# DLRM tower kernel: separate semaphores for the two id broadcasts, PSUM banks of the z contraction split by head half, and their hand-over between PE and ACT

A Trainium2 kernel in raw Bass, reviewed for correctness before it was run.

## The reference

~~~python
import numpy as np
import jax
import jax.numpy as jnp
def _softmax(x, axis=-1):
    return jax.nn.softmax(x, axis=axis)
def _gelu(x):
    return jax.nn.gelu(x, approximate=True)
def _silu(x):
    return jax.nn.silu(x)
def _sigmoid(x):
    return jax.nn.sigmoid(x)
def _layernorm(x, axis=-1, eps=1e-05):
    m = jnp.mean(x, axis=axis, keepdims=True)
    v = jnp.var(x, axis=axis, keepdims=True)
    return (x - m) / jnp.sqrt(v + eps)
def _scatter_add(tgt, idx, src, axis=0):
    return tgt.at[idx].add(src)
def _segment_sum(src, seg, n):
    return jax.ops.segment_sum(src, seg, n)
kernel_name = 'mk_dlrm_tower_d1_rec_r8_2d8ee4'
def setup_inputs(seed: int=0):
    np.random.seed(seed)
    _w = jnp.asarray
    def _rec_inputs():
        import jax
        import jax.numpy as jnp
        _tk = jax.random.key(seed)
        dense_ctx = jax.random.normal(jax.random.fold_in(_tk, 190), (2048, 16), jnp.float32)
        ids = jnp.stack([jax.random.randint(jax.random.fold_in(_tk, 200 + f), (2048,), 0, v, jnp.int32) for f, v in enumerate([12500, 1250, 1250, 125000, 1000, 1250, 12500, 1000, 12500, 125000, 1000, 12500, 1250, 1000, 125000, 1000])], axis=1)
        tbl_0 = 0.05 * jax.random.normal(jax.random.fold_in(_tk, 500 + 0), (12500, 16), jnp.float32)
        tbl_1 = 0.05 * jax.random.normal(jax.random.fold_in(_tk, 500 + 1), (1250, 16), jnp.float32)
        tbl_2 = 0.05 * jax.random.normal(jax.random.fold_in(_tk, 500 + 2), (1250, 16), jnp.float32)
        tbl_3 = 0.05 * jax.random.normal(jax.random.fold_in(_tk, 500 + 3), (125000, 16), jnp.float32)
        tbl_4 = 0.05 * jax.random.normal(jax.random.fold_in(_tk, 500 + 4), (1000, 16), jnp.float32)
        tbl_5 = 0.05 * jax.random.normal(jax.random.fold_in(_tk, 500 + 5), (1250, 16), jnp.float32)
        tbl_6 = 0.05 * jax.random.normal(jax.random.fold_in(_tk, 500 + 6), (12500, 16), jnp.float32)
        tbl_7 = 0.05 * jax.random.normal(jax.random.fold_in(_tk, 500 + 7), (1000, 16), jnp.float32)
        tbl_8 = 0.05 * jax.random.normal(jax.random.fold_in(_tk, 500 + 8), (12500, 16), jnp.float32)
        tbl_9 = 0.05 * jax.random.normal(jax.random.fold_in(_tk, 500 + 9), (125000, 16), jnp.float32)
        tbl_10 = 0.05 * jax.random.normal(jax.random.fold_in(_tk, 500 + 10), (1000, 16), jnp.float32)
        tbl_11 = 0.05 * jax.random.normal(jax.random.fold_in(_tk, 500 + 11), (12500, 16), jnp.float32)
        tbl_12 = 0.05 * jax.random.normal(jax.random.fold_in(_tk, 500 + 12), (1250, 16), jnp.float32)
        tbl_13 = 0.05 * jax.random.normal(jax.random.fold_in(_tk, 500 + 13), (1000, 16), jnp.float32)
        tbl_14 = 0.05 * jax.random.normal(jax.random.fold_in(_tk, 500 + 14), (125000, 16), jnp.float32)
        tbl_15 = 0.05 * jax.random.normal(jax.random.fold_in(_tk, 500 + 15), (1000, 16), jnp.float32)
        _rk = jax.random.fold_in(_tk, 7)
        r_x0 = -0.000233584 + 0.999828 * jax.random.normal(jax.random.fold_in(_rk, 101), (2048, 39, 16), jnp.float32)
        W_top1 = 0.0606339 * jax.random.normal(jax.random.fold_in(_tk, 801), (272, 512), jnp.float32)
        W_top2 = 0.0441942 * jax.random.normal(jax.random.fold_in(_tk, 802), (512, 256), jnp.float32)
        W_top3 = 0.0625 * jax.random.normal(jax.random.fold_in(_tk, 803), (256, 1), jnp.float32)
        b_top1 = jnp.zeros((512,), jnp.float32)
        b_top2 = jnp.zeros((256,), jnp.float32)
        return (dense_ctx, ids, tbl_0, tbl_1, tbl_2, tbl_3, tbl_4, tbl_5, tbl_6, tbl_7, tbl_8, tbl_9, tbl_10, tbl_11, tbl_12, tbl_13, tbl_14, tbl_15, r_x0, W_top1, b_top1, W_top2, b_top2, W_top3)
    dense_ctx, ids, tbl_0, tbl_1, tbl_2, tbl_3, tbl_4, tbl_5, tbl_6, tbl_7, tbl_8, tbl_9, tbl_10, tbl_11, tbl_12, tbl_13, tbl_14, tbl_15, r_x0, W_top1, b_top1, W_top2, b_top2, W_top3 = _rec_inputs()
    def _L0_rec_setup():
        import jax, jax.numpy as jnp
        import numpy as np
        B, S, F, D, K = (1024, 16, 39, 16, 16)
        key = jax.random.key(seed)
        k1, k2, k3, k4, k5 = jax.random.split(key, 5)
        xl = jax.random.normal(k1, (B, S, D), dtype=jnp.float32)
        x0 = jax.random.normal(k2, (B, F, D), dtype=jnp.float32)
        w = jnp.broadcast_to(jnp.eye(D, dtype=jnp.float32), (K, D, D)) + 0.02 * jax.random.normal(k3, (K, D, D), dtype=jnp.float32)
        alpha = jnp.ones((S * F, K), dtype=jnp.float32) + 0.02 * jax.random.normal(k4, (S * F, K), dtype=jnp.float32)
        hv = jnp.ones((K, D, 1), dtype=jnp.float32) + 0.02 * jax.random.normal(k5, (K, D, 1), dtype=jnp.float32)
        return {'xl': xl, 'x0': x0, 'w': w, 'alpha': alpha, 'hv': hv}
    _L0_rec_all = _L0_rec_setup()
    _L0_rec_in = {k: v for k, v in _L0_rec_all.items() if k in ('w', 'alpha', 'hv')}
    del _L0_rec_all
    return {'dense_ctx': dense_ctx, 'ids': ids, 'tbl_0': tbl_0, 'tbl_1': tbl_1, 'tbl_2': tbl_2, 'tbl_3': tbl_3, 'tbl_4': tbl_4, 'tbl_5': tbl_5, 'tbl_6': tbl_6, 'tbl_7': tbl_7, 'tbl_8': tbl_8, 'tbl_9': tbl_9, 'tbl_10': tbl_10, 'tbl_11': tbl_11, 'tbl_12': tbl_12, 'tbl_13': tbl_13, 'tbl_14': tbl_14, 'tbl_15': tbl_15, 'r_x0': r_x0, 'W_top1': W_top1, 'b_top1': b_top1, 'W_top2': W_top2, 'b_top2': b_top2, 'W_top3': W_top3, 'L0_rec_w': _L0_rec_in['w'], 'L0_rec_alpha': _L0_rec_in['alpha'], 'L0_rec_hv': _L0_rec_in['hv']}
def reference(dense_ctx, ids, tbl_0, tbl_1, tbl_2, tbl_3, tbl_4, tbl_5, tbl_6, tbl_7, tbl_8, tbl_9, tbl_10, tbl_11, tbl_12, tbl_13, tbl_14, tbl_15, r_x0, W_top1, b_top1, W_top2, b_top2, W_top3, L0_rec_w, L0_rec_alpha, L0_rec_hv):
    import jax
    import jax.numpy as jnp
    def _L0_rec_ref(xl, x0, w, alpha, hv):
        import jax, jax.numpy as jnp
        import numpy as np
        B, S, F, D, K = (1024, 16, 39, 16, 16)
        b, s, d = xl.shape
        f = x0.shape[1]
        A = jnp.repeat(x0, s, axis=1)
        Bm = jnp.repeat(xl, f, axis=2).reshape(b, s * f, d)
        out = jnp.einsum('bnh,bnd,nk,khd,kd->bkh', A, Bm, alpha, w, hv[..., 0])
        return out
    e = jnp.stack([tbl_0[ids[:, 0]], tbl_1[ids[:, 1]], tbl_2[ids[:, 2]], tbl_3[ids[:, 3]], tbl_4[ids[:, 4]], tbl_5[ids[:, 5]], tbl_6[ids[:, 6]], tbl_7[ids[:, 7]], tbl_8[ids[:, 8]], tbl_9[ids[:, 9]], tbl_10[ids[:, 10]], tbl_11[ids[:, 11]], tbl_12[ids[:, 12]], tbl_13[ids[:, 13]], tbl_14[ids[:, 14]], tbl_15[ids[:, 15]]], axis=1)
    z = _L0_rec_ref(e, r_x0, L0_rec_w, L0_rec_alpha, L0_rec_hv)
    z = z.reshape(z.shape[0], -1)
    h = jnp.concatenate([z, dense_ctx], axis=1)
    h = jnp.maximum(h @ W_top1 + b_top1, 0.0)
    h = jnp.maximum(h @ W_top2 + b_top2, 0.0)
    y = h @ W_top3
    return y
_drawn_inputs = setup_inputs
def setup_inputs(seed=0):
    import zlib
    import numpy as np
    out = dict(_drawn_inputs(seed))
    spreads = {'b_top1': (0.0, 0.1), 'b_top2': (0.0, 0.1)}
    factors = {}
    for name, (base, spread) in spreads.items():
        noise = np.random.default_rng([zlib.crc32(name.encode()), seed]).standard_normal(out[name].shape)
        drawn = base * np.exp(spread * noise) if base else spread * noise
        out[name] = jnp.asarray(drawn.astype(out[name].dtype))
    for name, factor in factors.items():
        out[name] = (out[name] * factor).astype(out[name].dtype)
    return out
~~~

## The kernel before

This version failed with a semaphore race:

~~~text
SemaphoreRace: DVE (I-851) waits for semaphore $105 in_ids_b >= 16, which can be met by SP (I-61) (incremented it to 16) and also by SP (I-70) (incremented it to 32): on hardware the wait may pass after either.
~~~

~~~python
from contextlib import ExitStack
import concourse.bass as bass
from concourse import mybir
B, F, S, D, K = 2048, 39, 16, 16, 16
P = 128
BT = 4
CH = BT * P
NCH = B // CH
FT = (F + 7) // 8
HP = D // 2
QH = HP // 2
HB = CH // 2
UNITS = 2 * FT
CW = 8
ZW = 2 * K
X_SLOTS = 5
VOCAB = [12500, 1250, 1250, 125000, 1000, 1250, 12500, 1000, 12500, 125000, 1000, 12500, 1250, 1000, 125000, 1000]
TP = 125
NEW = [[0, 1, 2, 3], [4, 5, 6], [7, 8, 9], [10, 11, 12, 13], [14, 15]]
HOT_FIRST = [[1], [4, 5], [7], [10, 12, 13], [15]]
HOT_LATER = [[1], [4, 5], [7], [10, 13], [15]]
HOT = sum(HOT_LATER, []) + [f for f in sum(HOT_FIRST, []) if f not in sum(HOT_LATER, [])]
N_LATER = len(sum(HOT_LATER, []))
N_HOT = len(HOT)
KT = {f: VOCAB[f] // TP for f in HOT}
KT_AT = {f: sum(KT[g] for g in HOT[:n]) for n, f in enumerate(HOT)}
KT_ALL = sum(KT.values())
H1, H2 = 512, 256
def _windows():
    found = []
    for ft in range(FT):
        fs = range(8 * ft, min(8 * ft + 8, F))
        found.append(next((base, inner) for base in range(S * D) for inner in range(4, 9)
                          if all(0 <= 256 * f // F - (base + 13 * (f % 8 // 2) + inner * (f % 2))
                                 and (256 * f + 255) // F - (base + 13 * (f % 8 // 2) + inner * (f % 2)) < CW
                                 for f in fs)))
    return found
WINDOWS = _windows()
def window_start(f):
    base, inner = WINDOWS[f // 8]
    return base + 13 * (f % 8 // 2) + inner * (f % 2)
AT_IDENT, AT_H_MASK, AT_K_MASK = 0, P, 3 * P
N_CONSTS = 3 * P + K
EC = max(window_start(f) for f in range(8 * FT)) + CW
TABLES_0 = {-1: [(0, 0), (0, 1)], 0: [(0, 2)], 1: [(0, 3)], 2: [(0, 4)], 3: [(1, 0)], 4: [(1, 1)], 5: [(1, 2)],
            6: [(1, 3)], 7: [(1, 4)]}
WINS_0 = {-1: [(0, 0)], 0: [(0, 1)], 1: [(0, 2)], 2: [(0, 3)], 3: [(0, 4)], 5: [(1, 0)], 6: [(1, 1)], 7: [(1, 2)],
          8: [(1, 3)], 9: [(1, 4)]}
TABLES_N = {0: [(1, 0)], 2: [(1, 1)], 4: [(1, 2)], 6: [(1, 3)], 7: [(1, 4)]}
WINS_N = {5: [(1, 0)], 6: [(1, 1)], 7: [(1, 2)], 8: [(1, 3)], 9: [(1, 4)]}
TOWER_STEPS = [[("layer1", 0), ("layer1", 1)], [("layer1", 2), ("layer1", 3)], [("layer2", 0)], [("layer2", 1)],
               [("layer3", 0)]]
def _sequence():
    tables, wins = [], []
    for slot in range(-1, UNITS):
        for c, g in TABLES_0.get(slot, []):
            tables += [(c, f, slot) for f in (HOT_LATER if c else HOT_FIRST)[g]]
        wins += WINS_0.get(slot, [])
    return tables, wins
SEQ_TABLES, SEQ_WINS = _sequence()
def program(nc, t):
    fp32, bf16, fp16, i32 = mybir.dt.float32, mybir.dt.bfloat16, mybir.dt.float16, mybir.dt.int32
    ALU, ACT = mybir.AluOpType, mybir.ActivationFunctionType
    AX = mybir.AxisListType
    ctx = ExitStack()
    with ctx:
        def sb(name, shape, dt):
            return ctx.enter_context(nc.sbuf_tensor(name, shape, dt))
        def sem(name):
            return ctx.enter_context(nc.semaphore(name))
        banks = [ctx.enter_context(nc.psum_tensor(f"bank{n}", [P, 512], fp32)) for n in range(8)]
        z_bank, o_bank, v_bank, w_bank = banks[0:2], banks[2:4], banks[4], banks[5:8]
        consts = sb("consts", [P, N_CONSTS], fp32)
        ident = consts[:, AT_IDENT:AT_IDENT + P]
        h_mask = consts[:, AT_H_MASK:AT_H_MASK + 2 * P]
        k_mask = consts[:, AT_K_MASK:AT_K_MASK + K]
        row_no = sb("row_no", [P, KT_ALL], fp32)
        alpha = sb("alpha", [P, FT, K], fp32)
        alpha_r = sb("alpha_r", [P, 2, FT, K], fp32)
        alpha_p = sb("alpha_p", [P, FT, 3, K], bf16)
        w_hv = sb("w_hv", [P, 2, D + 1], fp32)
        v_dk = sb("v_dk", [P, 2, D], fp32)
        v_diag = sb("v_diag", [P, 2, 2 * P], fp32)
        m_w = sb("m_w", [P, FT, 2 * P], fp32)
        table = sb("table", [TP, KT_ALL, D], fp32)
        parts = sb("parts", [TP, KT_ALL, 3, D], bf16)
        ids_all = sb("ids_all", [P, B // P, S], i32)
        ids_now = sb("ids_now", [P, BT, S], i32)
        ids_flat = sb("ids_flat", [P, S * B // P], i32)
        ids_half = sb("ids_half", [P, S * B // P], fp16)
        ids_b = sb("ids_b", [TP, N_LATER, B - CH], fp16)
        ids_b0 = sb("ids_b0", [TP, N_HOT, CH], fp16)
        onehot = sb("onehot", [TP, 2, max(KT.values()), CH], bf16)
        e = sb("e", [P, BT, EC], fp32)
        e_cols = sb("e_cols", [P, BT, FT * P], fp32)
        e_win = sb("e_win", [P, FT, CH], fp32)
        x0 = sb("x0", [P, X_SLOTS, HP * HB], fp32)
        prod = sb("prod", [P, 2, HP * HB], fp32)
        tower = sb("tower", [P, FT * D // 4 * P + FT * P], fp32)
        h1 = tower[:, 0:4 * HB].rearrange("p (a c) -> p a c", a=H1 // P)
        h2 = tower[:, 4 * HB:6 * HB].rearrange("p (a c) -> p a c", a=H2 // P)
        z_t = tower[:, 6 * HB:8 * HB].rearrange("p (a c) -> p a c", a=2)
        n_win = FT * D // 2 * P
        windows_c = tower[:, 0:n_win // 2].bitcast(bf16).rearrange("p (g d c) -> p g d c", g=FT, d=D // 2)
        ab = tower[:, n_win // 2:n_win // 2 + FT * P].rearrange("p (g c) -> p g c", g=FT)
        rest_1 = sb("rest_1", [TP, 2, KT[HOT[0]], D], fp32)
        spare = x0[:, 3:5, :].rearrange("p a c -> p (a c)")
        n_rest = (KT_ALL - KT[HOT[0]]) * D
        rest = [spare[0:TP, n * n_rest:(n + 1) * n_rest].rearrange("p (k d) -> p k d", d=D) for n in range(2)]
        ab_t = spare[:, 2 * n_rest:2 * n_rest + FT * 2 * P].rearrange("p (g a c) -> p g a c", g=FT, a=2)
        w1_ctx = sb("w1_ctx", [D, H1 + B], fp32)
        w1_z = sb("w1_z", [P, 2, H1], fp32)
        w2 = sb("w2", [P, H1 // P, H2], fp32)
        b_w3 = sb("b_w3", [P, (H1 + 2 * H2) // P], fp32)
        b1, b2, w3 = b_w3[:, 0:H1 // P], b_w3[:, H1 // P:(H1 + H2) // P], b_w3[:, (H1 + H2) // P:]
        y_row = sb("y_row", [1, HB], fp32)
        in_ids = sem("in_ids")
        in_ids_flat = sem("in_ids_flat")
        ids_stored = sem("ids_stored")
        in_ids_b0 = [sem(f"in_ids_b0_{n}") for n in range(2)]
        in_ids_b = sem("in_ids_b")
        in_row_no = sem("in_row_no")
        in_small = sem("in_small")
        in_alpha = sem("in_alpha")
        in_win = sem("in_win")
        in_table_1 = sem("in_table_1")
        in_tables = sem("in_tables")
        in_tower = sem("in_tower")
        in_x0 = [sem(f"in_x0_{slot}") for slot in range(X_SLOTS)]
        gathered = [sem(f"gathered_{g}") for g in range(FT)]
        y_stored = sem("y_stored")
        ids_cast = sem("ids_cast")
        padded = sem("padded")
        v_made = sem("v_made")
        v_spread = sem("v_spread")
        alpha_split = sem("alpha_split")
        alpha_rest = sem("alpha_rest")
        ab_summed = sem("ab_summed")
        ab_kept = sem("ab_kept")
        ab_turned = sem("ab_turned")
        ab_t_kept = sem("ab_t_kept")
        m_summed = sem("m_summed")
        m_kept = sem("m_kept")
        split_1 = sem("split_1")
        rest_1_made = sem("rest_1_made")
        split = sem("split")
        rest_made = sem("rest_made")
        ids_copied = sem("ids_copied")
        gathers_begun = sem("gathers_begun")
        hot_made = sem("hot_made")
        hot_used = sem("hot_used")
        rows_kept = sem("rows_kept")
        e_spread = sem("e_spread")
        win_turned = sem("win_turned")
        win_kept = sem("win_kept")
        prod_made = sem("prod_made")
        z_summed = sem("z_summed")
        z_kept = sem("z_kept")
        h1_summed = sem("h1_summed")
        h1_made = sem("h1_made")
        h2_summed = sem("h2_summed")
        h2_made = sem("h2_made")
        y_summed = sem("y_summed")
        y_kept = sem("y_kept")
        N_SMALL_LOADS, N_TOWER_LOADS = 2, 4
        HEAD = KT[HOT[0]]
        def place_table(i, first, c, f):
            if first:
                return [s[:2] for s in SEQ_TABLES].index((c, f))
            return i * N_LATER + (len(SEQ_TABLES) - N_LATER + sum(HOT_LATER, []).index(f))
        def place_window(i, first, c, ft):
            if first:
                return SEQ_WINS.index((c, ft))
            return i * FT + (len(SEQ_WINS) - FT + ft)
        def hot_tables(i, first, slot):
            return [(c, f) for c, g in (TABLES_0 if first else TABLES_N).get(slot, [])
                    for f in (HOT_FIRST if c == 0 else HOT_LATER)[g]]
        def windows_of(first, slot):
            return (WINS_0 if first else WINS_N).get(slot, [])
        def spreads_that_read(i, first, ft):
            return place_window(i, first, 0, min(ft + 1, FT - 1)) + 1 if first else \
                (i - 1) * FT + (len(SEQ_WINS) - FT + min(ft + 1, FT - 1)) + 1
        def place_slot(first, c, f):
            return place_table(0, True, c, f) % 2 if first else sum(HOT_LATER, []).index(f) % 2
        def hot_free(i, first, c, f):
            if first:
                return place_table(0, True, c, f) - 1
            n = sum(HOT_LATER, []).index(f)
            return i * N_LATER + (len(SEQ_TABLES) - N_LATER + max(n - 1, 0))
        def group_of(f):
            return next(g for g in range(FT) if f in NEW[g])
        ab_bank = w_bank + o_bank
        turned_bank = [v_bank, z_bank[0], z_bank[1], w_bank[0], w_bank[1]]
        m_bank = [w_bank[2], w_bank[0], w_bank[1]]
        block = ctx.enter_context(nc.Block())
        @block.sync
        def _(sp):
            def load_x0(unit, slot):
                sp.dma_start(x0[:, slot, :], t["x0"][bass.ds(unit * 2 * CW, 2 * CW), :].unsqueeze(1).to_broadcast(
                    [2 * CW, CW, HP * HB])).then_inc(in_x0[slot], 16)
            def ids_to_all(out, fields, rows):
                return sp.dma_start(out, t["ids_half"][fields, rows].unsqueeze(0).to_broadcast(
                    [TP, fields.stop - fields.start, rows.stop - rows.start]))
            sp.dma_start(ids_flat[:], t["ids_t"].rearrange("f (a b) -> (f a) b", b=S * B // P)).then_inc(in_ids_flat, 16)
            sp.dma_start(windows_c, t["windows_c"].bitcast(bf16)).then_inc(in_win, 16)
            sp.dma_start(ids_all[:], t["ids"].rearrange("(t p) f -> p t f", p=P)).then_inc(in_ids, 16)
            sp.wait_ge(ids_stored, 16)
            ids_to_all(ids_b0[:, 0:1, :], slice(0, 1), slice(0, CH)).then_inc(in_ids_b0[0], 16)
            load_x0(0, 0)
            ids_to_all(ids_b0[:, 1:, :], slice(1, N_HOT), slice(0, CH)).then_inc(in_ids_b0[1], 16)
            for unit in range(1, 3):
                load_x0(unit, unit)
            ids_to_all(ids_b[:, :, 0:CH], slice(0, N_LATER), slice(CH, 2 * CH)).then_inc(in_ids_b, 16)
            sp.wait_ge(split, 3)
            sp.wait_ge(m_summed, (FT + 1) // 2)
            for unit in range(3, X_SLOTS):
                load_x0(unit, unit)
            sp.dma_start(w1_z[:], t["w1_z"].rearrange("(a p) n -> p a n", p=P)).then_inc(in_tower, 16)
            sp.dma_start(w1_ctx[:], t["w1_ctx"]).then_inc(in_tower, 16)
            sp.dma_start(b_w3[:], t["b_w3"]).then_inc(in_tower, 16)
            sp.dma_start(w2[:], t["w2"].rearrange("(a p) n -> p a n", p=P)).then_inc(in_tower, 16)
            ids_to_all(ids_b[:, :, CH:], slice(0, N_LATER), slice(2 * CH, B)).then_inc(in_ids_b, 16)
            def reload_x0(i, u):
                sp.wait_ge(prod_made, i * UNITS + u + 1)
                load_x0(i * UNITS + u + X_SLOTS, u % X_SLOTS)
            with sp.Fori(0, NCH - 1) as i:
                for u in range(UNITS):
                    reload_x0(i, u)
            for u in range(UNITS - X_SLOTS):
                reload_x0(NCH - 1, u)
        @block.gpsimd
        def _(pool):
            def gathers(g, hot):
                for f in NEW[g]:
                    if f not in hot:
                        for bt in range(BT):
                            nc.gpsimd.indirect_dma_start(
                                out=e[:, bt, f * D:(f + 1) * D], out_offset=None, in_=t[f"tbl_{f}"][:, :],
                                in_offset=bass.IndirectOffsetOnAxis(ap=ids_now[:, bt, f:f + 1], axis=0)
                            ).then_inc(gathered[g], 16)
            def per_chunk(g):
                return 16 * BT * (len(NEW[g]) - len(HOT_LATER[g]))
            def in_first(g):
                return 16 * BT * (len(NEW[g]) - len(HOT_FIRST[g]))
            pool.wait_ge(in_ids, 16)
            nc.gpsimd.tensor_copy(ids_now[:], ids_all[:, 0:BT, :]).then_inc(ids_copied, 1)
            pool.wait_ge(ids_copied, 1)
            for g in range(FT):
                gathers(g, HOT_FIRST[g])
            def chunk_gathers(c, second):
                for g in range(FT):
                    fields = slice(NEW[g][0], NEW[g][-1] + 1)
                    pool.wait_ge(gathered[g], (c - 1) * per_chunk(g) + in_first(g))
                    pool.sem_inc(gathers_begun, 1)
                    nc.gpsimd.tensor_copy(ids_now[:, :, fields], ids_all[:, bass.ds(c * BT, BT), fields]).then_inc(ids_copied, 1)
                    pool.wait_ge(e_spread, spreads_that_read(c - 1, second, g))
                    pool.sem_inc(gathers_begun, 1)
                    pool.wait_ge(ids_copied, (c - 1) * FT + g + 2)
                    pool.sem_inc(gathers_begun, 1)
                    gathers(g, HOT_LATER[g])
            chunk_gathers(1, True)
            with pool.Fori(2, NCH) as c:
                chunk_gathers(c, False)
        @block.vector
        def _(dve):
            def make_hot(i, first, c, f):
                at = place_table(i, first, c, f)
                slot = place_slot(first, c, f)
                if not first or at >= 2:
                    dve.wait_ge(hot_used, hot_free(i, first, c, f))
                n = HOT.index(f)
                if first and c == 0:
                    dve.wait_ge(in_ids_b0[min(n, 1)], 16)
                    ids = ids_b0[:, n, :]
                else:
                    dve.wait_ge(in_ids_b, 16 if first else 32)
                    ids = ids_b[:, n, bass.ds(i * CH, CH)]
                for k in range(KT[f]):
                    last = nc.vector.tensor_scalar(onehot[:, slot, k, :], ids, row_no[0:TP, KT_AT[f] + k:KT_AT[f] + k + 1],
                                                   None, ALU.is_equal)
                last.then_inc(hot_made, 1)
            def keep_rows(i, first, c, f):
                dve.wait_ge(hot_used, place_table(i, first, c, f) + 1)
                if not (first and c == 0):
                    dve.wait_ge(e_spread, spreads_that_read(i, first, group_of(f)))
                parts_ps = o_bank[place_slot(first, c, f)][:, 0:BT * 3 * D].rearrange("p (b s d) -> p b d s", b=BT, s=3)
                nc.vector.tensor_reduce(e[:, :, f * D:(f + 1) * D], parts_ps, AX.X, ALU.add).then_inc(rows_kept, 1)
            dve.wait_ge(in_ids_flat, 16)
            nc.vector.tensor_scalar(ids_half[:], ids_flat[:], 2048.0, None, ALU.min).then_inc(ids_cast, 1)
            nc.vector.memset(e[:, :, S * D:], 0.0).then_inc(padded, 1)
            dve.wait_ge(in_alpha, 16)
            for n in range(3):
                src = alpha[:] if n == 0 else alpha_r[:, n - 1, :, :]
                if n > 0:
                    dve.wait_ge(alpha_rest, n)
                nc.vector.tensor_copy(alpha_p[:, :, n, :], src).then_inc(alpha_split, 1)
                if n < 2:
                    dve.wait_ge(alpha_split, n + 1)
                    nc.vector.tensor_tensor(alpha_r[:, n, :, :], src, alpha_p[:, :, n, :], ALU.subtract).then_inc(alpha_rest, 1)
            dve.wait_ge(in_small, 16 * N_SMALL_LOADS)
            for a in range(2):
                last = nc.vector.tensor_scalar(v_dk[:, a, :], w_hv[:, a, 0:D], w_hv[:, a, D:D + 1], None, ALU.mult)
            last.then_inc(v_made, 1)
            dve.wait_ge(v_made, 1)
            for a in range(2):
                last = nc.vector.tensor_tensor(
                    v_diag[:, a, :].rearrange("p (g k h) -> p g k h", g=HP, k=K),
                    v_dk[:, a, :].rearrange("p (g h) -> p g h", g=HP).unsqueeze(2).to_broadcast([P, HP, K, 2]),
                    k_mask.unsqueeze(1).unsqueeze(3).to_broadcast([P, HP, K, 2]), ALU.mult)
            last.then_inc(v_spread, 1)
            dve.wait_ge(in_table_1, 16)
            for n in range(3):
                src = table[:, 0:HEAD, :] if n == 0 else rest_1[:, n - 1, :, :]
                if n > 0:
                    dve.wait_ge(rest_1_made, n)
                nc.vector.tensor_copy(parts[:, 0:HEAD, n, :], src).then_inc(split_1, 1)
                if n < 2:
                    dve.wait_ge(split_1, n + 1)
                    nc.vector.tensor_tensor(rest_1[:, n, :, :], src, parts[:, 0:HEAD, n, :], ALU.subtract).then_inc(rest_1_made, 1)
            for ft in range(FT):
                dve.wait_ge(ab_summed, ft + 1)
                nc.vector.tensor_reduce(ab[:, ft, :].rearrange("p (d k) -> p d k", k=K),
                                        ab_bank[ft][:, 0:D // 2 * 3 * K].rearrange("p (d s k) -> p d k s", s=3, k=K),
                                        AX.X, ALU.add).then_inc(ab_kept, 1)
            dve.wait_ge(in_row_no, 16)
            def make_rest(n):
                dve.wait_ge(split, n + 1)
                if n == 1:
                    dve.wait_ge(rest_made, 1)
                nc.vector.tensor_tensor(rest[n], table[:, HEAD:, :] if n == 0 else rest[0], parts[:, HEAD:, n, :],
                                        ALU.subtract).then_inc(rest_made, 1)
            pending = []
            def keep_pending(i, first, keep_if):
                for item in [x for x in pending if keep_if(x)]:
                    pending.remove(item)
                    keep_rows(i, first, item[1], item[2])
            def make_tables(i, first, slot):
                for c, f in hot_tables(i, first, slot):
                    if first:
                        place = place_table(0, True, c, f)
                        keep_pending(i, first, lambda x: x[0] <= place - 2)
                    else:
                        place = sum(HOT_LATER, []).index(f)
                    make_hot(i, first, c, f)
                    pending.append((place, c, f, slot))
            def cut_m(n):
                dve.wait_ge(m_summed, n + 1)
                groups = min(2, FT - 2 * n)
                nc.vector.tensor_tensor(m_w[:, 2 * n:2 * n + groups, :],
                                        m_bank[n][:, 0:groups * 2 * P].rearrange("p (a c) -> p a c", a=groups),
                                        h_mask.unsqueeze(1).to_broadcast([P, groups, 2 * P]), ALU.mult).then_inc(m_kept, 1)
            make_rest(0)
            head = hot_tables(0, True, -1)
            make_hot(0, True, *head[0])
            make_rest(1)
            cut_m(0)
            keep_rows(0, True, *head[0])
            for c, f in head[1:]:
                make_hot(0, True, c, f)
                pending.append((place_table(0, True, c, f), c, f, -1))
            cut_m(1)
            cut_m(2)
            def chunk_units(i, first, more):
                for u in range(UNITS):
                    ft = u % FT
                    dve.wait_ge(in_x0[u % X_SLOTS], i * 32 + 16 * (u // X_SLOTS + 1))
                    if u < FT:
                        dve.wait_ge(win_kept, place_window(i, True, 0, ft) + 1 if first
                                    else (i - 1) * FT + (len(SEQ_WINS) - FT + ft) + 1)
                    if not first or u >= 2:
                        dve.wait_ge(z_summed, i * UNITS + u - 1)
                    nc.vector.tensor_tensor(
                        prod[:, u % 2, :].rearrange("p (q b) -> p q b", q=HP),
                        x0[:, u % X_SLOTS, :].rearrange("p (q b) -> p q b", q=HP),
                        e_win[:, ft, u // FT * HB:(u // FT + 1) * HB].unsqueeze(1).to_broadcast([P, HP, HB]),
                        ALU.mult).then_inc(prod_made, 1)
                    if more:
                        make_tables(i, first, u)
                        keep_pending(i, first, lambda x: x[3] < u)
                if more:
                    keep_pending(i, first, lambda x: True)
            chunk_units(0, True, True)
            with dve.Fori(1, NCH - 1) as i:
                chunk_units(i, False, True)
            chunk_units(NCH - 1, False, False)
        @block.scalar
        def _(act):
            act.dma_start(alpha[:], t["alpha"].rearrange("(g p) k -> p g k", p=P)).then_inc(in_alpha, 16)
            act.wait_ge(ids_cast, 1)
            act.dma_start(t["ids_half"].rearrange("f (a b) -> (f a) b", b=S * B // P), ids_half[:]).then_inc(ids_stored, 16)
            act.dma_start(consts[:], t["consts"]).then_inc(in_small, 16)
            act.dma_start(w_hv[:], t["w_hv"].rearrange("(a p) h -> p a h", p=P)).then_inc(in_small, 16)
            def load_table(f):
                return act.dma_start(table[:, KT_AT[f]:KT_AT[f] + KT[f], :], t[f"tbl_{f}"].rearrange("(p k) d -> p k d", p=TP))
            load_table(HOT[0]).then_inc(in_table_1, 16)
            act.dma_start(row_no[:], t["row_no"]).then_inc(in_row_no, 16)
            for f in HOT[1:]:
                load_table(f).then_inc(in_tables, 16)
            act.wait_ge(in_tables, 16 * (N_HOT - 1))
            nc.scalar.copy(parts[:, HEAD:, 0, :], table[:, HEAD:, :]).then_inc(split, 1)
            for ft in range(FT):
                act.wait_ge(ab_turned, ft + 1)
                src = turned_bank[ft][:, 0:2 * CW * CW].rearrange("p (m c) -> p m c", c=CW)
                nc.scalar.copy(ab_t[:, ft, :, :].rearrange("p s (f h c) -> p (s f) h c", h=2, c=CW),
                               src.unsqueeze(2).to_broadcast([P, 2 * 8, 2, CW])).then_inc(ab_t_kept, 1)
            for n in range(2):
                act.wait_ge(rest_made, n + 1)
                nc.scalar.copy(parts[:, HEAD:, n + 1, :], rest[n]).then_inc(split, 1)
            def spread_e(i, first, c, ft):
                hot = (HOT_FIRST if first and c == 0 else HOT_LATER)[ft]
                act.wait_ge(rows_kept, place_table(i, first, c, hot[-1]) + 1)
                begun = BT * (len(NEW[ft]) - len(HOT_FIRST[ft]))
                if not (first and c == 0):
                    begun = (i + 1) * (BT * (len(NEW[ft]) - len(HOT_LATER[ft]))) + begun
                act.wait_ge(gathered[ft], begun * 16)
                if first and c == 0:
                    act.wait_ge(padded, 1)
                else:
                    act.wait_ge(win_turned, place_window(0, True, 0, ft) + 1 if first
                                else (i - 1) * FT + (len(SEQ_WINS) - FT + ft) + 1)
                base, inner = WINDOWS[ft]
                for lo in range(2):
                    for bt in range(BT):
                        src = bass.AP(e, bt * EC + base + inner * lo, [[BT * EC, P], [13, 4], [0, 2], [1, CW]])
                        dst = bass.AP(e_cols, bt * FT * P + ft * P + 2 * CW * lo,
                                      [[BT * FT * P, P], [4 * CW, 4], [CW, 2], [1, CW]])
                        last = nc.scalar.copy(dst, src)
                last.then_inc(e_spread, 1)
            def keep_windows(i, first, c, ft):
                act.wait_ge(win_turned, place_window(i, first, c, ft) + 1)
                if not (first and c == 0):
                    act.wait_ge(prod_made, i * UNITS + FT + ft + 1)
                nc.scalar.copy(e_win[:, ft, :], v_bank[:]).then_inc(win_kept, 1)
            spread_e(0, True, 0, 0)
            keep_windows(0, True, 0, 0)
            def tower_step(n, step):
                layer, m = step
                if layer == "layer1":
                    act.wait_ge(h1_summed, n * (H1 // P) + m + 1)
                    nc.scalar.activation(h1[:, m, :], w_bank[m % 3][:, 0:HB], ACT.Relu, bias=b1[:, m:m + 1]).then_inc(h1_made, 1)
                elif layer == "layer2":
                    act.wait_ge(h2_summed, n * (H2 // P) + m + 1)
                    nc.scalar.activation(h2[:, m, :], w_bank[m + 1][:, 0:HB], ACT.Relu, bias=b2[:, m:m + 1]).then_inc(h2_made, 1)
                else:
                    act.wait_ge(y_summed, n + 1)
                    nc.scalar.copy(y_row[:], w_bank[0][0:1, 0:HB]).then_inc(y_kept, 1)
                    act.wait_ge(y_kept, n + 1)
                    act.dma_start(t["out"][bass.ds(n, 1), :], y_row[:]).then_inc(y_stored, 16)
            def chunk_rest(i, first, more):
                def windows(slot):
                    for c, ft in (windows_of(first, slot) if more else []):
                        spread_e(i, first, c, ft)
                        keep_windows(i, first, c, ft)
                for u in range(UNITS):
                    windows(u)
                    half, step = divmod(u, FT)
                    now = 2 * i + half
                    if u >= FT or not first:
                        if step == FT - 1 and not (first and half == 1):
                            act.wait_ge(y_stored, (now - 1) * 16)
                        for piece in TOWER_STEPS[step]:
                            tower_step(now - 1, piece)
                    if step == FT - 1:
                        act.wait_ge(z_summed, i * UNITS + u + 1)
                        nc.scalar.copy(z_t[:].rearrange("p a c -> p (a c)"), z_bank[half][:]).then_inc(z_kept, 1)
            chunk_rest(0, True, True)
            with act.Fori(1, NCH - 1) as i:
                chunk_rest(i, False, True)
            chunk_rest(NCH - 1, False, False)
            act.wait_ge(y_stored, 16 * (2 * NCH - 1))
            for piece in sum(TOWER_STEPS, []):
                tower_step(2 * NCH - 1, piece)
            act.wait_ge(y_stored, 16 * 2 * NCH)
        @block.tensor
        def _(pe):
            def table_rows(i, tables, first):
                for c, f in tables:
                    at = place_table(i, first, c, f)
                    pe.wait_ge(hot_made, at + 1)
                    if not first or at >= 2:
                        pe.wait_ge(rows_kept, hot_free(i, first, c, f))
                    half = place_slot(first, c, f)
                    for bt in range(BT):
                        for k in range(KT[f]):
                            last = nc.tensor.matmul(o_bank[half][:, bt * 3 * D:(bt + 1) * 3 * D],
                                                    onehot[:, half, k, bt * P:(bt + 1) * P],
                                                    parts[:, KT_AT[f] + k, :, :].rearrange("p s d -> p (s d)"),
                                                    start=k == 0, stop=k == KT[f] - 1)
                    last.then_inc(hot_used, 1)
            def turn_windows(i, first, slot):
                for c, ft in windows_of(first, slot):
                    at = place_window(i, first, c, ft)
                    pe.wait_ge(e_spread, at + 1)
                    if not first or at >= 1:
                        pe.wait_ge(win_kept, at)
                    for bt in range(BT):
                        last = nc.tensor.transpose(v_bank[:, bt * P:(bt + 1) * P], e_cols[:, bt, ft * P:(ft + 1) * P], ident)
                    last.then_inc(win_turned, 1)
            pe.wait_ge(alpha_split, 3)
            pe.wait_ge(in_win, 16)
            for ft in range(FT):
                for d in range(D // 2):
                    last = nc.tensor.matmul(ab_bank[ft][:, d * 3 * K:(d + 1) * 3 * K], windows_c[:, ft, d, :],
                                            alpha_p[:, ft, :, :].rearrange("p s k -> p (s k)"), start=True, stop=True)
                last.then_inc(ab_summed, 1)
            pe.wait_ge(in_small, 16 * N_SMALL_LOADS)
            for ft in range(FT):
                pe.wait_ge(ab_kept, ft + 1)
                nc.tensor.transpose(turned_bank[ft][:, 0:P], ab[:, ft, :], ident).then_inc(ab_turned, 1)
            pe.wait_ge(v_spread, 1)
            def sum_m(n):
                for ft in range(2 * n, min(2 * n + 2, FT)):
                    pe.wait_ge(ab_t_kept, min(ft + 2, FT))
                    at = ft % 2 * 2 * P
                    for a in range(2):
                        last = nc.tensor.matmul(m_bank[n][:, at:at + 2 * P], ab_t[:, ft, a, :], v_diag[:, a, :],
                                                start=a == 0, stop=a == 1)
                last.then_inc(m_summed, 1)
            sum_m(0)
            pe.wait_ge(split_1, 3)
            head = hot_tables(0, True, -1)
            table_rows(0, head[:1], True)
            turn_windows(0, True, -1)
            sum_m(1)
            sum_m(2)
            pe.wait_ge(split, 3)
            table_rows(0, head[1:], True)
            pe.wait_ge(m_kept, (FT + 1) // 2)
            def contract(i, u):
                half, ft = divmod(u, FT)
                pe.wait_ge(prod_made, i * UNITS + u + 1)
                for hp in range(HP):
                    a, q = divmod(hp, QH)
                    last = nc.tensor.matmul(z_bank[half][q * ZW:(q + 1) * ZW, a * HB:(a + 1) * HB],
                                            m_w[:, ft, hp * ZW:(hp + 1) * ZW], prod[:, u % 2, hp * HB:(hp + 1) * HB],
                                            start=ft == 0 and a == 0, stop=ft == FT - 1)
                last.then_inc(z_summed, 1)
            def tower_step(n, step):
                layer, m = step
                if layer == "layer1":
                    if m == 0:
                        pe.wait_ge(z_kept, n + 1)
                    if m == 3:
                        pe.wait_ge(h1_made, n * (H1 // P) + 1)
                    out = w_bank[m % 3][:, 0:HB]
                    for k in range(2):
                        nc.tensor.matmul(out, w1_z[:, k, m * P:(m + 1) * P], z_t[:, k, :], start=k == 0, stop=False)
                    nc.tensor.matmul(out, w1_ctx[:, m * P:(m + 1) * P], w1_ctx[:, bass.ds(H1 + n * HB, HB)],
                                     start=False, stop=True).then_inc(h1_summed, 1)
                elif layer == "layer2":
                    for k in range(H1 // P):
                        if m == 0:
                            pe.wait_ge(h1_made, n * (H1 // P) + max(k, 2) + 1)
                        last = nc.tensor.matmul(w_bank[m + 1][:, 0:HB], w2[:, k, m * P:(m + 1) * P], h1[:, k, :],
                                                start=k == 0, stop=k == H1 // P - 1)
                    last.then_inc(h2_summed, 1)
                else:
                    for k in range(H2 // P):
                        pe.wait_ge(h2_made, n * (H2 // P) + k + 1)
                        last = nc.tensor.matmul(w_bank[0][0:1, 0:HB], w3[:, k:k + 1], h2[:, k, :],
                                                start=k == 0, stop=k == H2 // P - 1)
                    last.then_inc(y_summed, 1)
            def chunk_all(i, first, more):
                for u in range(UNITS):
                    half, step = divmod(u, FT)
                    if not first and step == 0:
                        pe.wait_ge(z_kept, 2 * i + half - 1)
                    contract(i, u)
                    if more:
                        if first:
                            turn_windows(i, first, u)
                        table_rows(i, hot_tables(i, first, u), first)
                        if not first:
                            turn_windows(i, first, u)
                    if u >= FT or not first:
                        if first and u == FT:
                            pe.wait_ge(in_tower, 16 * N_TOWER_LOADS)
                        for piece in TOWER_STEPS[step]:
                            tower_step(2 * i + half - 1, piece)
            chunk_all(0, True, True)
            with pe.Fori(1, NCH - 1) as i:
                chunk_all(i, False, True)
            chunk_all(NCH - 1, False, False)
            for piece in sum(TOWER_STEPS, []):
                tower_step(2 * NCH - 1, piece)
def _constants():
    import numpy as np
    part = np.arange(P)
    windows_c = np.zeros((P, FT, D // 2, 2, 8, CW), np.uint16)
    for f in range(F):
        for g in range(256):
            j, d = divmod(g, D)
            windows_c[(f % 8) * 16 + j, f // 8, d // 2, d % 2, f % 8, (256 * f + g) // F - window_start(f)] = 0x3F80
    h_mask = ((part[:, None] // CW) % 2 == np.arange(2 * P)[None, :] % 2).astype(np.float32)
    k_mask = (part[:, None] % K == np.arange(K)[None, :]).astype(np.float32)
    row_no = np.concatenate([part[:, None] * KT[f] + np.arange(KT[f])[None, :] for f in HOT], axis=1).astype(np.float32)
    return {"windows_c": windows_c.reshape(P, FT, D // 2, P), "row_no": row_no,
            "consts": np.concatenate([np.eye(P, dtype=np.float32), h_mask, k_mask], axis=1)}
def kernel(**inputs):
    import numpy as np
    import concourse.bacc as bacc
    from concourse.bass_utils import run_bass_kernel_spmd
    a = {name: np.asarray(value) for name, value in inputs.items()}
    w1 = a["W_top1"]
    x0 = np.concatenate([a["r_x0"], np.zeros((B, 8 * FT - F, D), np.float32)], axis=1)
    x0 = x0.reshape(2 * NCH, HB, FT, 8, HP, 2).transpose(0, 2, 3, 5, 4, 1)
    arrays = _constants()
    arrays.update({f"tbl_{f}": a[f"tbl_{f}"] for f in range(S)})
    arrays.update({
        "ids": a["ids"], "ids_t": a["ids"].T[HOT + [f for f in range(S) if f not in HOT]],
        "x0": x0.reshape(NCH * UNITS * 2 * CW, HP * HB),
        "alpha": np.concatenate([a["L0_rec_alpha"], np.zeros((P * FT - S * F, K), np.float32)]),
        "w_hv": np.concatenate([a["L0_rec_w"].transpose(2, 0, 1), a["L0_rec_hv"].transpose(1, 0, 2)], axis=2)
                .reshape(D // 2, 2, K, D + 1).transpose(1, 0, 2, 3).reshape(D * K, D + 1),
        "w1_z": w1[0:K * D].reshape(K, HP, 2, H1).transpose(1, 0, 2, 3).reshape(K * D, H1),
        "w1_ctx": np.concatenate([w1[K * D:], a["dense_ctx"].T], axis=1), "w2": a["W_top2"],
        "b_w3": np.concatenate([a["b_top1"].reshape(H1 // P, P), a["b_top2"].reshape(H2 // P, P),
                                a["W_top3"].reshape(H2 // P, P)]).T,
    })
    arrays = {f"{name}_dram": np.ascontiguousarray(value) for name, value in arrays.items()}
    nc = bacc.Bacc("TRN2", target_bir_lowering=False, num_devices=1)
    t = {name.removesuffix("_dram"): nc.dram_tensor(name, value.shape, mybir.dt.from_np(value.dtype), kind="ExternalInput").ap()
         for name, value in arrays.items()}
    t["ids_half"] = nc.dram_tensor("ids_half_dram", (S, B), mybir.dt.float16).ap()
    out = nc.dram_tensor("out_dram", (B, 1), mybir.dt.float32, kind="ExternalOutput").ap()
    t["out"] = out.rearrange("(c b) o -> c (b o)", c=2 * NCH)
    program(nc, t)
    return run_bass_kernel_spmd(nc, [arrays], core_ids=[0]).results[0]["out_dram"]
~~~

## The change

The two broadcast loads that fill `ids_b` now each have their own semaphore, so a wait names the load it needs. The z accumulation is laid out with one accumulation group per PSUM bank and 32-partition quadrant, using `z_bank[a]` for the two halves of the head pairs instead of one bank per batch half. ACT empties the two banks with separate copies, and each copy releases its bank to PE for the next batch half. ACT also waits for the tower weights itself before it first uses the biases.

~~~diff
--- before.py
+++ after.py
@@ -117,9 +117,9 @@
         in_ids = sem("in_ids")
         in_ids_flat = sem("in_ids_flat")
         ids_stored = sem("ids_stored")
         in_ids_b0 = [sem(f"in_ids_b0_{n}") for n in range(2)]
-        in_ids_b = sem("in_ids_b")
+        in_ids_b = [sem(f"in_ids_b_{n}") for n in range(2)]
         in_row_no = sem("in_row_no")
         in_small = sem("in_small")
         in_alpha = sem("in_alpha")
         in_win = sem("in_win")
@@ -209,18 +209,18 @@
             load_x0(0, 0)
             ids_to_all(ids_b0[:, 1:, :], slice(1, N_HOT), slice(0, CH)).then_inc(in_ids_b0[1], 16)
             for unit in range(1, 3):
                 load_x0(unit, unit)
-            ids_to_all(ids_b[:, :, 0:CH], slice(0, N_LATER), slice(CH, 2 * CH)).then_inc(in_ids_b, 16)
+            ids_to_all(ids_b[:, :, 0:CH], slice(0, N_LATER), slice(CH, 2 * CH)).then_inc(in_ids_b[0], 16)
             sp.wait_ge(split, 3)
             sp.wait_ge(m_summed, (FT + 1) // 2)
             for unit in range(3, X_SLOTS):
                 load_x0(unit, unit)
             sp.dma_start(w1_z[:], t["w1_z"].rearrange("(a p) n -> p a n", p=P)).then_inc(in_tower, 16)
             sp.dma_start(w1_ctx[:], t["w1_ctx"]).then_inc(in_tower, 16)
             sp.dma_start(b_w3[:], t["b_w3"]).then_inc(in_tower, 16)
             sp.dma_start(w2[:], t["w2"].rearrange("(a p) n -> p a n", p=P)).then_inc(in_tower, 16)
-            ids_to_all(ids_b[:, :, CH:], slice(0, N_LATER), slice(2 * CH, B)).then_inc(in_ids_b, 16)
+            ids_to_all(ids_b[:, :, CH:], slice(0, N_LATER), slice(2 * CH, B)).then_inc(in_ids_b[1], 16)
             def reload_x0(i, u):
                 sp.wait_ge(prod_made, i * UNITS + u + 1)
                 load_x0(i * UNITS + u + X_SLOTS, u % X_SLOTS)
             with sp.Fori(0, NCH - 1) as i:
@@ -272,9 +272,9 @@
                 if first and c == 0:
                     dve.wait_ge(in_ids_b0[min(n, 1)], 16)
                     ids = ids_b0[:, n, :]
                 else:
-                    dve.wait_ge(in_ids_b, 16 if first else 32)
+                    dve.wait_ge(in_ids_b[0 if first else 1], 16)
                     ids = ids_b[:, n, bass.ds(i * CH, CH)]
                 for k in range(KT[f]):
                     last = nc.vector.tensor_scalar(onehot[:, slot, k, :], ids, row_no[0:TP, KT_AT[f] + k:KT_AT[f] + k + 1],
                                                    None, ALU.is_equal)
@@ -454,16 +454,19 @@
                 for u in range(UNITS):
                     windows(u)
                     half, step = divmod(u, FT)
                     now = 2 * i + half
+                    if first and u == FT:
+                        act.wait_ge(in_tower, 16 * N_TOWER_LOADS)
                     if u >= FT or not first:
                         if step == FT - 1 and not (first and half == 1):
                             act.wait_ge(y_stored, (now - 1) * 16)
                         for piece in TOWER_STEPS[step]:
                             tower_step(now - 1, piece)
                     if step == FT - 1:
                         act.wait_ge(z_summed, i * UNITS + u + 1)
-                        nc.scalar.copy(z_t[:].rearrange("p a c -> p (a c)"), z_bank[half][:]).then_inc(z_kept, 1)
+                        for a in range(2):
+                            nc.scalar.copy(z_t[:, a, :], z_bank[a][:, 0:HB]).then_inc(z_kept, 1)
             chunk_rest(0, True, True)
             with act.Fori(1, NCH - 1) as i:
                 chunk_rest(i, False, True)
             chunk_rest(NCH - 1, False, False)
@@ -525,22 +528,23 @@
             sum_m(2)
             pe.wait_ge(split, 3)
             table_rows(0, head[1:], True)
             pe.wait_ge(m_kept, (FT + 1) // 2)
-            def contract(i, u):
+            def contract(i, first, u):
                 half, ft = divmod(u, FT)
                 pe.wait_ge(prod_made, i * UNITS + u + 1)
                 for hp in range(HP):
                     a, q = divmod(hp, QH)
-                    last = nc.tensor.matmul(z_bank[half][q * ZW:(q + 1) * ZW, a * HB:(a + 1) * HB],
-                                            m_w[:, ft, hp * ZW:(hp + 1) * ZW], prod[:, u % 2, hp * HB:(hp + 1) * HB],
-                                            start=ft == 0 and a == 0, stop=ft == FT - 1)
+                    if ft == 0 and q == 0 and not (first and half == 0):
+                        pe.wait_ge(z_kept, (2 * i + half - 1) * 2 + a + 1)
+                    last = nc.tensor.matmul(z_bank[a][q * ZW:(q + 1) * ZW, 0:HB], m_w[:, ft, hp * ZW:(hp + 1) * ZW],
+                                            prod[:, u % 2, hp * HB:(hp + 1) * HB], start=ft == 0, stop=ft == FT - 1)
                 last.then_inc(z_summed, 1)
             def tower_step(n, step):
                 layer, m = step
                 if layer == "layer1":
                     if m == 0:
-                        pe.wait_ge(z_kept, n + 1)
+                        pe.wait_ge(z_kept, 2 * n + 2)
                     if m == 3:
                         pe.wait_ge(h1_made, n * (H1 // P) + 1)
                     out = w_bank[m % 3][:, 0:HB]
                     for k in range(2):
@@ -562,11 +566,9 @@
                     last.then_inc(y_summed, 1)
             def chunk_all(i, first, more):
                 for u in range(UNITS):
                     half, step = divmod(u, FT)
-                    if not first and step == 0:
-                        pe.wait_ge(z_kept, 2 * i + half - 1)
-                    contract(i, u)
+                    contract(i, first, u)
                     if more:
                         if first:
                             turn_windows(i, first, u)
                         table_rows(i, hot_tables(i, first, u), first)
~~~

## The check

The check is the build for the chip, then a run in the instruction-level simulator with its race detector on. The run must end, and the outputs must be finite and agree with the reference within bounds. The ways it can end:

A. it passes
B. a data race: two accesses to the same memory (SBUF, PSUM or DRAM) that nothing orders, a PSUM bank conflict among them
C. a semaphore race: a wait that different increments can meet, or an increment or clear that is not ordered with a wait and can change what the wait sees
D. deadlock or hang: instructions wait on each other for ever, whether the build finds the cycle, the simulator stops, or the run times out
E. NaN or inf turns up in an output or on the way
F. wrong values: finite, but they differ from the reference by more than the check allows
G. a read of memory that was never written or still holds another tile's data, or an access out of bounds
H. the build refuses the kernel: no space, an operand or instruction that the hardware rules do not allow, or a check of the builder such as low-precision accumulation
I. the chip stops the program with an error

## The review, before the run

**Id semaphores.** `in_ids_b[0]` and `in_ids_b[1]` each receive one DMA of 16.
- DVE waits `in_ids_b[0 if first else 1]` at 16, so only one increment can meet each wait.
- The first chunk reads columns 0:512. Loop trips i=1,2 read 512:1024 and 1024:1536, all inside the second load.
- That second load may be in flight while the first chunk reads, but the bytes are disjoint.

**Other DMA semaphores.**
- `in_small` (32), `in_tables` (112) and `in_tower` (64) are waited at their full totals.
- `in_x0[slot]` is reloaded only after `prod_made`, hence after DVE's wait on that slot.
- `gathered[g]` is waited at batch totals. Pool issues the next batch only after `e_spread` shows that windows g and g+1 were read.
- Each `y_stored` wait equals the stores issued so far, for example 112 before the last tower.

**z banks, the riskiest place.** They are no longer double-buffered.
- ACT adds 2 to `z_kept` per batch half. Half number now = 2i+half waits `(2 * i + half - 1) * 2 + a + 1`.
- That gives 1 and 2 for half 1, 3 and 4 for half 2. Each value is the copy that emptied that same bank.
- The wait stands at q==0, so it covers hp 0 and hp 4. PE may refill bank 0 while ACT reads bank 1, which are different banks.
- Layer 1 waits `2 * n + 2`. The last tower, n=7, needs 16, and eight halves give 16.
- `start=ft == 0` opens one group per bank and quadrant. The Trainium skill's PSUM page limits the clear to the written quadrants of that bank, so the four q groups do not disturb each other.
- All 128 partitions of columns 0:HB are written before ACT reads them.
- `z_bank[1]` is now written at unit 0. It earlier served as `turned_bank[2]`, but `sum_m(1)` and `sum_m(2)` wait until `ab_t_kept` reaches 5, so it is free.

**Deadlock through the tighter wait.**
- PE at unit 5 needs ACT's step 4. There ACT has no windows, and its layer 3 needs only PE slot 4.
- PE at the next unit 0 needs ACT's step 9. That needs `rows_kept` for field 15 (made at unit 7, kept at unit 8), PE's turn and layer 3 at slot 9, and DVE's unit 9 product, which waits for unit 7's sum and for `in_x0[4]`.
- No dependency points forward.

**Hot tables.** Fifteen tables run in the first chunk and seven per later trip. The slot index restarts at 0 after an index-6 table that was also in slot 0. `max(n - 1, 0)` makes n=0 wait for all earlier tables, so this is closed.

**z_t and tower buffers.**
- ACT overwrites z_t at step 4, after waiting for all four `h1_summed` of the previous tower.
- `w_bank` reuse is guarded by `h1_made`, `h2_made`, and `z_kept` following the y copy in ACT order.
- z_t and h1 overlay `windows_c`, whose PE reads long precede `z_summed` 5.

**e, e_cols, e_win.**
- Windows 2 to 4 start at columns 104, 157 and 209, so each reads only its own group and the one before.
- EC is 263 and columns 256:263 are zeroed under `padded`.
- `e_win` is overwritten after `prod_made` reaches the second-half unit of that ft.
- `e_cols` is overwritten after `win_turned`.

**Layout and numerics.**
- Partition q*32+k*2+h of bank a matches the (hp, k, h) order of `w1_z`, and z_t[:, a] takes bank a.
- Field columns (256f+g)//39 match the reference's repeat and reshape.
- Tables and alpha use three bf16 parts and the rest is fp32. Hot ids below 1250 are exact in fp16.

**Build.** The new slices and wait expressions have forms already used elsewhere. SBUF comes to about 190 KiB per partition, under the usable 208.

Least trust goes to the single-buffered z hand-over, and next to the second `ids_b` load running beside first-chunk reads.

Chances: A 80, B 6, C 4, D 4, E 1, F 2, G 1, H 1, I 1.

Forecast: A

## The result

The version passed the check.

## Why

**The id broadcasts.** The earlier run decides this place. It stopped because the first-chunk wait of 16 on `in_ids_b` could be met by SP (I-61) or by SP (I-70).

Before the second load SP waits for `split` and `m_summed`. Neither waits for the first load to land, so both could be in flight on one count. The Trainium skill's page "DMA: Bandwidth & Descriptors" says that increments of several DMAs can together fill a wait before the first DMA is complete.

Now `dve.wait_ge(in_ids_b[0 if first else 1], 16)` names one load, and each semaphore receives 16 once. The first chunk reads columns 0:512 of `ids_b`. Loop trips i=1 and i=2 read 512:1024 and 1024:1536, both from the second load. Had the index been 0 in the loop as well, the wait would have named the first load, not the one those reads need (not run).

**Other shared DMA semaphores.** `in_tower`, `in_small` and `in_tables` each collect several loads, but every wait asks for the full total: 64, 32 and 112. `in_x0[slot]` grows over the trips, yet `reload_x0` waits for `prod_made` before it issues, so one load per slot is in flight.

**The z banks.** PE fills both banks in every batch half, and ACT empties both.
- ACT waits for `z_summed`, then makes two copies, each with `.then_inc(z_kept, 1)`. Eight halves give 16.
- PE waits `(2 * i + half - 1) * 2 + a + 1` at `q == 0`, that is before hp 0 for bank 0 and before hp 4 for bank 1. The values run from 1 and 2 for half 1 to 13 and 14 for half 7. Each is the copy that emptied that bank in the half before.
- With one wait at hp 0 for the first copy only, nothing would order PE's writes to bank 1 after ACT's read of it (not run).

**z_t.** Layer 1 reads both halves of `z_t`, and `pe.wait_ge(z_kept, 2 * n + 2)` covers both copies. For n=0 to 6 the `contract` placed before it on PE has already waited for that count. The last tower, n=7, follows the last `contract`, whose waits end at 14; the old `n + 1` would ask for 8 there, and nothing would order PE's reads of `z_t` after the last two copies (not run). ACT overwrites `z_t` only after waiting for all four `h1_summed` of the previous tower.

**Accumulation.** `start=ft == 0` opens one group per bank and 32-partition quadrant, because q moves the output by 32 partitions. No group clears another's bits.

**Earlier use of z_bank[1].** The bank is now written at unit 0, where the old `contract` first wrote it at unit 5. It served before as `turned_bank[2]`. `sum_m(1)` and `sum_m(2)` wait until `ab_t_kept` reaches 5, and both precede `contract` on PE, so ACT has read it.

**No cycle.** At unit 5 of the first chunk PE waits for ACT's copies of step 4. ACT's step 4 stands after unit 4's `z_summed`, has no window to turn and has no tower step in the first half. At step 9 ACT needs PE's window turn and layer 3 of slot 9, both placed before PE's next `contract`.

**Not settled.** Three things changed together and only the id race was reported. No run shows whether the old z layout, with two groups in one bank and quadrant, would have failed the check. Nor does one show that ACT's new `in_tower` wait was needed: PE already waits for `in_tower` before layer 1, and ACT reads `b1` only after `h1_summed`.

## On a chip

Nothing shown ran on a chip. The skill's PSUM page says that two engines in the same bank and quadrant at once raise an error there; by the code, the `z_kept` and `z_summed` waits keep PE and ACT apart in the z banks, but that was tested only in the simulator. Real DMA timing and the time lost by not double-buffering z are also open.

## The review in hindsight

The forecast was right. Two steps decided it. The first was matching each `in_ids_b` semaphore to one DMA of 16 and checking the column ranges trip by trip. The second was putting numbers into `(2 * i + half - 1) * 2 + a + 1` and finding that each value is the copy that emptied the same bank.

The review also saw that `z_bank[1]` is now written at unit 0 while it had served as `turned_bank[2]`, and closed that with the `ab_t_kept` waits. The earlier use of the bank does not stand on any changed line.

Two gaps did not affect the forecast. The review did not say why the old shared semaphore was unsafe although SP waits twice between the two loads: neither wait concerns the first load. It also listed `in_tower` only by its total, without noting that the new ACT wait repeats an order already given through PE and `h1_summed`.

## What to carry to other kernels

When several DMAs add to one semaphore, check for each wait whether it asks for the full total, or whether the next DMA is issued only after a wait that depends on the earlier one's arrival has been passed, be it the reader's or the issuer's own; where neither holds, increments of different DMAs can meet the wait, and a semaphore for each DMA is one remedy. A wait on some other semaphore between the two issues does not help unless it depends on the first DMA's arrival. When one hand-over is split into two, recount every wait on that semaphore, and look up what else used a bank that is now written earlier.
